# A change to a kernel

A Trainium2 kernel in raw Bass. Each change is traced through the code before it is run; then its result is given, and at the end why.

## The inputs

The reference program's inputs, by name, type and shape:

~~~text
x: float32 [2, 1024, 256]
ctx_1024: float32 [2, 77, 256]
mask_BxS2_bk0: bool [2, 77]
g_xattn: float32 [1]
g_ffn: float32 [1]
L0_xattn_W: float32 [256, 256]
L0_xattn_b: float32 [256]
L0_ffn_w_router: float32 [256, 8]
L0_ffn_fc1_w: float32 [8, 256, 512]
L0_ffn_fc2_w: float32 [8, 256, 256]
L0_ffn_gate_w: float32 [256, 512]
L0_ffn_up_w: float32 [256, 512]
L0_ffn_down_w: float32 [512, 256]
~~~

## The kernel

This version passes the check below. Parts that the changes do not touch are left out, as marked.

~~~python
import concourse.bass as bass
from concourse import mybir
from contextlib import ExitStack
F32 = mybir.dt.float32
F32R = mybir.dt.float32r
BF16 = mybir.dt.bfloat16
U16 = mybir.dt.uint16
I32 = mybir.dt.int32
U8 = mybir.dt.uint8
ALU = mybir.AluOpType
ACT = mybir.ActivationFunctionType
X = mybir.AxisListType.X
P = 128
B, S, D = 2, 1024, 256
J = 77
E, I = 8, 256
F = 512
TOK = B * S
NT = TOK // P
TB = S // P
NG = 8
GT = NT // NG
GN = GT * P
K = D // P
FC = F // P
NS = 4
SN = TOK // NS
ST = SN // P
UNITS = NS * FC
REGION = TOK + P
PAD_ROW = E * REGION
ROW = D + 4
F0, F1, F2, F3 = D // 2, D // 2 + 1, ROW - 2, ROW - 1
N_TILES = (2 * TOK + E * (P - 1)) // P
NOWHERE = 1.0e6
BIG = 1.0e30
EPS = 1e-5
SCH = 6
WCH = 3 * E
CHUNKS = SCH + WCH
SLOTS = 4
LOADS = 8
SMALL = 2 + K + K * E
NH = 2
HT = NT // NH
IN_A = 7
HELD = 2
U0 = UNITS - HELD
MID = tuple(IN_A + 2 * i for i in range(5))
LAST = tuple(range(CHUNKS - 3, CHUNKS))
LATER = {3: 1, 4: 1, 5: 1, 6: 1, 7: 1, 8: 1, 9: 2, 10: 2, 11: 2, 12: 3}
ORDER = list(range(SCH + 8)) + list(range(SCH + 12, CHUNKS)) + list(range(SCH + 8, SCH + 12))
def build(nc, x, ctx_t, ctx_in, mask, small, W_t, chunks, out):
    rows = nc.dram_tensor("rows", [PAD_ROW + P, 2 * ROW], U16).ap()
    halves = rows.rearrange("s (h c) -> (s h) c", h=2)
    parts = nc.dram_tensor("parts", [2 * TOK, D], F32).ap()
    x_v = x.rearrange("b (p t) d -> b p t d", t=TB)
    out_v = out.rearrange("b (p t) d -> b p t d", t=TB)
    parts_v = parts.rearrange("(k g p t) d -> k g p t d", k=2, g=NS, t=ST)
    with ExitStack() as ctx:
        here = [16640]
        def at_byte(name, shape, dt, byte):
            return nc.alloc_sbuf_tensor_at(name, shape, dt, offset=byte)
        def sb(name, shape, dt=F32):
            n = 1
            for d in shape[1:]:
                n *= d
            n *= 2 if dt in (BF16, U16) else 1 if dt is U8 else 4
            h = at_byte(name, shape, dt, here[0])
            here[0] += (n + 31) // 32 * 32
            return h
        def sem(name):
            return ctx.enter_context(nc.semaphore(name))
        ew_hi_at = here[0]
        ew_hi = sb("ew_hi", [P, WCH, 512], F32R)
        ew_lo_at = here[0]
        ew_lo = sb("ew_lo", [P, WCH, 512], F32R)
        sw_at = here[0]
        sw_hi = sb("sw_hi", [P, SCH, 512], F32R)
        sw_lo = sb("sw_lo", [P, SCH, 512], F32R)
        acc = sb("acc", [P, NT, D])
        hrows_at = here[0]
        hwords = sb("hwords", [P, NT + GT, 2 * ROW], U16)
        hrows = hwords[:].bitcast(F32)
        hsplit = hrows.rearrange("p i (k c) -> p i k c", k=K)
        hword = hwords[:].rearrange("p i (k c h) -> p i k c h", k=K, h=2)
        hplane = hwords[:].rearrange("p i (h c) -> p i h c", h=2)
        xt = at_byte("xt", [P, LOADS, K, P], F32, hrows_at)
        xinfo = at_byte("xinfo", [P, LOADS, 4], F32, hrows_at + LOADS * 1024)
        ht_hi_at = here[0]
        ht_hi = sb("ht_hi", [P, K, TOK], F32R)
        ht_lo_at = here[0]
        ht_lo = sb("ht_lo", [P, K, TOK], F32R)
        act = sb("act", [P, 2, 512])
        act_hi_at = here[0]
        act_hi = sb("act_hi", [P, 2, 512], F32R)
        act_lo_at = here[0]
        act_lo = sb("act_lo", [P, 2, 512], F32R)
        sw_raw = at_byte("sw_raw", [P, SCH, 512], F32, sw_at + SCH * 2048)
        ew_raw = at_byte("ew_raw", [P, WCH, 512], F32, ew_lo_at)
        a1 = ew_hi_at + 12 * 2048
        xn = [at_byte(f"xn{i}", [P, GT, D], F32, a1 + 2048 * i) for i in range(2)]
        xt_hi = [at_byte(f"xt_hi{i}", [P, K, GN], F32R, a1 + 4096 + 2048 * i) for i in range(2)]
        xt_lo = [at_byte(f"xt_lo{i}", [P, K, GN], F32R, act_lo_at + 2048 * i) for i in range(2)]
        xp = [at_byte(f"xp{i}", [P, K, GN], F32, a1 + 8192 + 2048 * i) for i in range(2)]
        wt = at_byte("wt", [P, K, D], F32, a1 + 12288)
        wt_hi = at_byte("wt_hi", [P, K, D], F32R, act_hi_at)
        wt_lo = at_byte("wt_lo", [P, K, D], F32R, act_hi_at + 2048)
        y_raw = at_byte("y_raw", [J, B, D], F32, a1 + 14336)
        y_lo = at_byte("y_lo", [J, B, D], F32R, a1 + 14336)
        y_hi = at_byte("y_hi", [J, B, D], F32R, ew_hi_at + 6 * 2048)
        yT = at_byte("yT", [P, K, B * J], F32, a1 + 16384)
        yp = at_byte("yp", [P, K, B * J], F32, a1 + 17664)
        a2 = a1 + 18944
        s_in = [at_byte(f"s_in{i}", [P, GT, J], F32, a2 + 640 * i) for i in range(2)]
        eT_hi = [at_byte(f"eT_hi{i}", [J, GN], F32R, a2 + 1280 + 1024 * i) for i in range(2)]
        eT_lo = [at_byte(f"eT_lo{i}", [J, GN], F32R, ew_hi_at + 7 * 2048 + 1024 * i) for i in range(2)]
        mbias = at_byte("mbias", [P, B, J], F32, a2 + 3328)
        mrow = at_byte("mrow", [P, B, J], U8, a2 + 3968)
        a3 = ew_hi_at + 8 * 2048
        lgx = at_byte("lgx", [P, HT, 2 * E], F32, a3)
        lg = at_byte("lg", [P, HT, E], F32, a3 + 512)
        qa = at_byte("qa", [P, HT, E], F32, a3 + 768)
        oh = at_byte("oh", [P, 2, HT, E], F32, a3 + 1024)
        place = at_byte("place", [P, HT, E], F32, a3 + 1536)
        q = at_byte("q", [P, 2, HT, E], F32, a3 + 1792)
        cmp9 = at_byte("cmp9", [P, N_TILES, E + 1], F32, a3 + 4096)
        cmp9b = at_byte("cmp9b", [P, N_TILES, E + 1], F32, a3 + 4096 + 1408)
        m_xt_hi = at_byte("m_xt_hi", [P, 2, D], F32R, ht_hi_at)
        m_xt_lo = at_byte("m_xt_lo", [P, 2, D], F32R, ht_hi_at + 2048)
        y_out = at_byte("y_out", [P, SLOTS, D], F32, ht_hi_at + 8192)
        low_buf = at_byte("low_buf", [P, NT, D], F32, ew_hi_at)
        high_buf = at_byte("high_buf", [P, NT, D], F32, ew_hi_at + 16384)
        ident = sb("ident", [P, P])
        ones = sb("ones", [P, P], BF16)
        before = sb("before", [P, P], BF16)
        sm = sb("sm", [P, SMALL])
        bcol = sm[:, 2:2 + K]
        wr_raw = sm[:, 2 + K:].rearrange("p (k e) -> p k e", e=E)
        wr = sb("wr", [P, K, 2 * E], F32R)
        tg = sb("tg", [P, 2])
        tgh = sb("tgh", [P, 2])
        half = sb("half", [P, GT * 2])
        st1 = sb("st1", [P, NT, 6])
        mv1 = sb("mv1", [P, NT, 2])
        nm1 = sb("nm1", [P, NT])
        ve1 = sb("ve1", [P, NT])
        rs1 = sb("rs1", [P, NT])
        st2 = sb("st2", [P, NT, 6])
        mv2 = sb("mv2", [P, NT, 2])
        nm2 = sb("nm2", [P, NT])
        ve2 = sb("ve2", [P, NT])
        rs2 = sb("rs2", [P, NT])
        nb2 = sb("nb2", [P, NT])
        s_max = sb("s_max", [P, NT])
        s_sum = sb("s_sum", [P, NT])
        s_inv = sb("s_inv", [P, NT])
        pick = sb("pick", [P, NT, E], BF16)
        mx = sb("mx", [P, 2, NT])
        idx = sb("idx", [P, 2, NT])
        wsm = sb("wsm", [P, 4, NT])
        slotf = sb("slotf", [P, 2, HT])
        slot = sb("slot", [P, NH, 2, HT], I32)
        e_m8 = sb("e_m8", [P, E])
        e_reg = sb("e_reg", [P, E])
        tix = sb("tix", [P, N_TILES])
        e9 = sb("e9", [P, E + 1])
        down3 = sb("down3", [P, SLOTS])
        cnt = sb("cnt", [P, E])
        cnti = sb("cnti", [P, 3, E], I32)
        cum = sb("cum", [P, 5, E])
        turns_f = sb("turns_f", [P, 2, SLOTS])
        turns_i = sb("turns_i", [P, 2, SLOTS], I32)
        turns_n = sb("turns_n", [P, 2, SLOTS], I32)
        t_exp = sb("t_exp", [P, N_TILES])
        t_expm = sb("t_expm", [P, N_TILES])
        t_w = sb("t_w", [P, N_TILES], I32)
        t_off = sb("t_off", [P, N_TILES], I32)
        t_offf = sb("t_offf", [P, N_TILES])
        dst_tmp = sb("dst_tmp", [P, N_TILES])
        dst = sb("dst", [P, N_TILES], I32)
        w_t = sb("w_t", [P, N_TILES])
        pad_rows = sb("pad_rows", [P, ROW])
        assert here[0] <= 229376, here[0]
        bank = [ctx.enter_context(nc.psum_tensor(f"bank{i}", [P, 512], F32)) for i in range(8)]
        GU = ((bank[0], bank[1]), (bank[2], bank[3]))
        BD = ((bank[4], bank[7]), (bank[5], bank[6]), (bank[4], bank[7]), (bank[5], bank[6]))
        BP = (bank[1], bank[7])
        M_H, M_Y, M_A = (bank[2], bank[3]), (bank[4], bank[7]), bank[1]
        names = """const_i const_c const_r const_m stats1 mean1 mean_first var_first rstd_first pre1 rstd1 xn_first xn_ready yp_ps yp_r tanh_g tg_half mask_b wr_h wr_l
            xt_ps xt_h xt_l wt_h wt_l y_h y_l xp_ps xp sc_ps sc_in sc_max sc_exp eT_ps eT_h eT_l mt_ps s_inv resid stats2 mean2 pre2 pow2 rstd2 h_ready h_planes
            hT_ps ht_h ht_l lg_ps lg_read rt picked rank_ps placed wts low_expert w_sign w_tanh fields slots t_expm scattered pads tb tiles_known
            chunk_h chunk_lp chunk_lv gate_ps up_ps sil prod act_h act_l dn_ps dn_added
            xT_h xT_l h1_ps m_sil m_prod aT_ps aT_h aT_l y2_ps y_sb dst_t dst_f w_f
            low_added done last_ps outs""".split()
        s = {n: sem(n) for n in names}
        x_in = [sem(f"x_in{g}") for g in range(NG)]
        small_in, wt_in, yT_in, y_in, mask_in = (sem(n) for n in ("small_in", "wt_in", "yT_in", "y_in", "mask_in"))
        chunk_in = [sem(f"chunk_in{i}") for i in range(CHUNKS // 2)]
        tile_in = [sem(f"tile_in{i}") for i in range(LOADS)]
        info_in = [sem(f"info_in{i}") for i in range(LOADS)]
        part_out = [sem(f"part_out{i}") for i in range(SLOTS)]
        low_in = [sem(f"low_in{g}") for g in range(NS)]
        high_in = [sem(f"high_in{g}") for g in range(NS)]
        def after(eng, name, value):
            if not (isinstance(value, int) and value <= 0):
                eng.wait_ge(s[name], value)
        def bc_mid(ap, n):
            return ap.unsqueeze(1).broadcast_to([ap.shape[0], n, ap.shape[1]])
        def bc_last(ap, n):
            return ap.unsqueeze(2).broadcast_to([ap.shape[0], ap.shape[1], n])
        def at(t3, i):
            return t3[:, bass.ds(i, 1), :].rearrange("p a d -> p (a d)")
        def batch_of(g):
            return g // (NG // B)
        def chunk_bufs(i):
            c = ORDER[i]
            raw_, hi_, lo_ = (sw_raw, sw_hi, sw_lo) if c < SCH else (ew_raw, ew_hi, ew_lo)
            c = c if c < SCH else c - SCH
            return raw_[:, c, :], hi_[:, c, :], lo_[:, c, :]
        def by_pool(i):
            return i < IN_A or i in MID + LAST
        def chunks_at(slot_):
            return 1 if 1 <= slot_ <= IN_A else 0
        def cut_lo(eng, i):
            after(eng, "chunk_h", i + 1)
            raw_, hi_, lo_ = chunk_bufs(i)
            eng.tensor_tensor(out=lo_, in0=raw_, in1=hi_.bitcast(F32), op=ALU.subtract)\
                .then_inc(s["chunk_lp" if by_pool(i) else "chunk_lv"], 1)
        block = ctx.enter_context(nc.Block())
        @block.sync
        def _(sp):
            def load_x(g):
                b, t = g // (NG // B), GT * (g % (NG // B))
                sp.dma_start(acc[:, GT * g:GT * g + GT, :], x_v[b, :, t:t + GT, :]).then_inc(x_in[g], 16)
            sp.dma_start(acc[0:P // 2, 0:GT, :], x_v[0, 0:P // 2, 0:GT, :]).then_inc(x_in[0], 16)
            load_x(1)
            sp.dma_start(sm[:], small).then_inc(small_in, 16)
            sp.dma_start(mrow[:], mask).then_inc(mask_in, 16)
            sp.wait_ge(x_in[0], 32)
            for g in range(2, NG):
                load_x(g)
            for i in range(0, CHUNKS, 2):
                c = ORDER[i]
                to = sw_raw[:, c:c + 2, :] if c < SCH else ew_raw[:, c - SCH:c - SCH + 2, :]
                sp.dma_start(to, chunks[c:c + 2].rearrange("c p n -> p c n")).then_inc(chunk_in[i // 2], 16)
            after(sp, "const_r", 6)
            sp.dma_start(rows[PAD_ROW:PAD_ROW + P, :], pad_rows[:].bitcast(U16)).then_inc(s["pads"], 16)
            after(sp, "tb", 2)
            for e in range(E):
                c = sp.value_load(cnti[0:1, 0, e:e + 1], min_val=0, max_val=TOK)
                sp.dma_start(rows[bass.ds(c + e * REGION, P), :], pad_rows[:].bitcast(U16)).then_inc(s["pads"], 16)
            after(sp, "pads", 16 * (E + 1))
            after(sp, "tiles_known", 3)
            off = [sp.value_load(t_off[0:1, t:t + 1], min_val=0, max_val=2 * PAD_ROW) for t in range(N_TILES)]
            after(sp, "scattered", 16 * 2 * NT)
            for t in range(N_TILES):
                i = t % LOADS
                after(sp, "xT_l", t - LOADS + 1)
                after(sp, "w_f", t - LOADS + 1)
                sp.dma_start_transpose(xt[:, i].bitcast(U16), halves[bass.ds(off[t], 2 * P), 0:D]).then_inc(tile_in[i], 16)
                sp.dma_start(xinfo[:, i, :].rearrange("p (h f) -> p h f", h=2),
                             halves[bass.ds(off[t], 2 * P), D:ROW].bitcast(F32).rearrange("(p h) f -> p h f", h=2))\
                    .then_inc(info_in[i], 16)
            for part, landed, buf in ((0, low_in, low_buf), (1, high_in, high_buf)):
                least = (TOK if part == 0 else 2 * TOK) // P // SLOTS
                n = [sp.value_load(turns_n[0:1, part, p:p + 1], min_val=16 * least, max_val=16 * N_TILES)
                     for p in range(SLOTS)]
                for p in range(SLOTS):
                    sp.wait_ge(part_out[p], n[p])
                for g in range(NS):
                    if g >= 2:
                        sp.wait_ge(landed[g - 2], 16)
                    sp.dma_start(buf[:, ST * g:ST * g + ST, :], parts_v[part, g])\
                        .then_inc(landed[g], 16)
            for g in range(NS - 1):
                after(sp, "done", g + 1)
                b, t = g // (NS // B), ST * (g % (NS // B))
                sp.dma_start(out_v[b, :, t:t + ST, :], acc[:, ST * g:ST * g + ST, :]).then_inc(s["outs"], 16)
            after(sp, "dn_added", TOK // P)
            sp.dma_start(out_v[B - 1, :, TB - 2:TB, :], acc[:, NT - 2:NT, :]).then_inc(s["outs"], 16)
            for p in range(SLOTS):
                sp.wait_ge(part_out[p], 16 * ((N_TILES + SLOTS - 1 - p) // SLOTS))
            after(sp, "outs", 16 * (NS + 1))
        @block.gpsimd
        def _(pool):
            pool.memset(ident[:], 0.0).then_inc(s["const_i"], 1)
            pool.memset(half[:], -0.5).then_inc(s["const_m"], 1)
            pool.wait_ge(s["const_i"], 1)
            pool.affine_select(out=ident[:], in_=ident[:], compare_op=ALU.not_equal, fill=1.0, base=0,
                               pattern=[[-1, P]], channel_multiplier=1).then_inc(s["const_i"], 1)
            pool.wait_ge(s["const_m"], 1)
            pre = {"1": 0, "2": 0}
            def rstd(which, sl, ve, mv, nm, rs):
                n = sl.stop - sl.start
                pool.tensor_scalar(ve[:, sl], mv[:, sl, 1], EPS, None, ALU.add).then_inc(s["pre" + which], 1)
                pool.tensor_scalar(nm[:, sl], mv[:, sl, 0], -1.0, None, ALU.mult).then_inc(s["pre" + which], 1)
                pre[which] += 2
                pool.wait_ge(s["pre" + which], pre[which])
                return pool.tensor_tensor(out=rs[:, sl], in0=ve[:, sl], in1=half[:, 0:n], op=ALU.pow)
            def rstd_first(g0, g1):
                pool.wait_ge(s["mean1"], g1)
                rstd("1", slice(GT * g0, GT * g1), ve1, mv1, nm1, rs1).then_inc(s["rstd1"], g1 - g0)
            def norm_first(g):
                after(pool, "rstd1", g + 1)
                after(pool, "xt_ps", g - 1)
                for j in range(GT):
                    i = GT * g + j
                    pool.tensor_scalar(xn[g % 2][:, j, :], acc[:, i, :], nm1[:, i:i + 1], rs1[:, i:i + 1],
                                       ALU.add, ALU.mult).then_inc(s["xn_ready"], 1)
            def rstd_second(g):
                pool.wait_ge(s["mean2"], g + 1)
                sl = slice(GT * g, GT * g + GT)
                rstd("2", sl, ve2, mv2, nm2, rs2).then_inc(s["pow2"], 1)
                pool.wait_ge(s["pow2"], g + 1)
                pool.tensor_tensor(out=nb2[:, sl], in0=nm2[:, sl], in1=rs2[:, sl], op=ALU.mult).then_inc(s["rstd2"], 1)
            after(pool, "var_first", 1)
            pool.tensor_tensor(out=rs1[:, 0:1], in0=ve1[:, 0:1], in1=half[:, 0:1], op=ALU.pow)\
                .then_inc(s["rstd_first"], 1)
            after(pool, "var_first", 2)
            pool.tensor_tensor(out=rs1[:, 1:GT], in0=ve1[:, 1:GT], in1=half[:, 1:GT], op=ALU.pow)\
                .then_inc(s["rstd1"], 1)
            rstd_first(1, 2)
            pool.memset(ones[:], 1.0).then_inc(s["const_c"], 1)
            norm_first(1)
            rstd_first(2, 3)
            def constants():
                pool.wait_ge(s["const_c"], 1)
                pool.affine_select(out=before[:], in_=ones[:], compare_op=ALU.is_gt, fill=0.0, base=0,
                                   pattern=[[1, P]], channel_multiplier=-1).then_inc(s["const_c"], 1)
                for t_, step_, n_, base_, by_row in ((e_m8, 1, E, -E, 0), (e_reg, REGION, E, 0, 0),
                                                     (tix, 1, N_TILES, 0, 0), (e9, 1, E + 1, 0, 0),
                                                     (down3, -1, SLOTS, SLOTS - 1, 0)):
                    pool.iota(t_[:], pattern=[[step_, n_]], base=base_, channel_multiplier=by_row,
                              allow_small_or_imprecise_dtypes=True).then_inc(s["const_c"], 1)
                pool.iota(hrows[:, 0:NT, F0].rearrange("p (g t) -> p g t", g=NS), pattern=[[SN, NS], [1, ST]], base=0,
                          channel_multiplier=ST, allow_small_or_imprecise_dtypes=True).then_inc(s["const_r"], 1)
                pool.memset(pad_rows[:, 0:F0], 0.0).then_inc(s["const_r"], 1)
                pool.memset(pad_rows[:, F0:F1], NOWHERE).then_inc(s["const_r"], 1)
                pool.memset(pad_rows[:, F1:ROW], 0.0).then_inc(s["const_r"], 3)
            def weight_fields(h):
                sl = slice(HT * h, HT * h + HT)
                after(pool, "tg_half", 2)
                after(pool, "w_tanh", h + 1)
                pool.tensor_scalar(hrows[:, sl, F2], wsm[:, 3, sl], tgh[:, 0:1], tgh[:, 0:1], ALU.mult, ALU.add)\
                    .then_inc(s["fields"], 1)
                pool.tensor_scalar(hrows[:, sl, F3], wsm[:, 3, sl], tgh[:, 1:2], None, ALU.mult)\
                    .then_inc(s["fields"], 1)
            def scatter(h, n0, n1):
                if n0 == 0:
                    after(pool, "fields", 2 * (h + 1))
                    after(pool, "low_expert", h + 1)
                    after(pool, "const_r", 6)
                    after(pool, "slots", h + 1)
                for n in range(n0, n1):
                    k, i = n % 2, n // 2
                    after(pool, "h_planes", 2 * ((HT * h + i) // GT + 1))
                    pool.indirect_dma_start(
                        out=rows, out_offset=bass.IndirectOffsetOnAxis(ap=slot[:, h, k, i:i + 1], axis=0),
                        in_=hwords[:, HT * h + i, :], in_offset=None, bounds_check=PAD_ROW - 1, oob_is_err=False,
                    ).then_inc(s["scattered"], 16)
            done = 0
            for t in range(NG):
                if t + 2 < NG:
                    norm_first(t + 2)
                if 0 <= t - 2:
                    rstd_second(t - 2)
                if t + 3 < NG:
                    rstd_first(t + 3, t + 4)
                if t == 0:
                    constants()
                for i in range(done, done + chunks_at(t - 1)):
                    cut_lo(pool, i)
                done += chunks_at(t - 1)
            for i in range(done, IN_A):
                cut_lo(pool, i)
            weight_fields(0)
            scatter(0, 0, 1)
            rstd_second(NG - 2)
            scatter(0, 1, 3)
            rstd_second(NG - 1)
            scatter(0, 3, 8)
            cut_lo(pool, MID[0])
            scatter(0, 8, 12)
            cut_lo(pool, MID[1])
            scatter(0, 12, 2 * HT)
            cut_lo(pool, MID[2])
            weight_fields(1)
            scatter(1, 0, 6)
            cut_lo(pool, MID[3])
            scatter(1, 6, 11)
            cut_lo(pool, MID[4])
            scatter(1, 11, 2 * HT)
            for i in LAST:
                cut_lo(pool, i)
            for t in range(N_TILES):
                after(pool, "dst_f", t + 1)
                after(pool, "y_sb", t + 1)
                pool.indirect_dma_start(
                    out=parts, out_offset=bass.IndirectOffsetOnAxis(ap=dst[:, t:t + 1], axis=0),
                    in_=y_out[:, t % SLOTS, :], in_offset=None, bounds_check=2 * TOK - 1, oob_is_err=False,
                ).then_inc(part_out[t % SLOTS], 16)
        @block.scalar
        def _(a):
            a.dma_start(acc[P // 2:P, 0:GT, :], x_v[0, P // 2:P, 0:GT, :]).then_inc(x_in[0], 16)
            a.dma_start(wt[:], W_t).then_inc(wt_in, 16)
            a.dma_start(yT[:], ctx_t).then_inc(yT_in, 16)
            a.dma_start(y_raw[:], ctx_in).then_inc(y_in, 16)
            def hi(out_, in_, name):
                return a.activation(out_, in_, ACT.Identity).then_inc(s[name], 1)
            def cut_hi(i):
                a.wait_ge(chunk_in[i // 2], 16)
                if i == IN_A:
                    after(a, "mt_ps", NG)
                if i == CHUNKS - 4:
                    after(a, "tiles_known", 3)
                hi(chunk_bufs(i)[1], chunk_bufs(i)[0], "chunk_h")
            a.wait_ge(small_in, 16)
            a.activation(tg[:], sm[:, 0:2], ACT.Tanh).then_inc(s["tanh_g"], 1)
            hi(wr[:, :, 0:E], wr_raw, "wr_h")
            a.wait_ge(wt_in, 16)
            hi(wt_hi[:], wt[:], "wt_h")
            def cut_context():
                a.wait_ge(y_in, 16)
                after(a, "tanh_g", 1)
                a.activation(y_hi[:], y_raw[:], ACT.Identity, scale=tg[0:J, 0:1]).then_inc(s["y_h"], 1)
            def context_relu():
                after(a, "yp_ps", 1)
                for o in range(K):
                    a.activation(yp[:, o, :], bank[5][:, o * B * J:(o + 1) * B * J], ACT.Relu, bias=bcol[:, o:o + 1])\
                        .then_inc(s["yp_r"], 1)
            def copy_xt(g):
                after(a, "xt_ps", g + 1)
                after(a, "xp_ps", K * (g - 1))
                hi(xt_hi[g % 2][:].rearrange("p k n -> p (k n)"), bank[0][:], "xt_h")
            def project_relu(g):
                after(a, "sc_ps", g - 1)
                for o in range(K):
                    after(a, "xp_ps", K * g + o + 1)
                    a.activation(xp[g % 2][:, o, :], BP[o][:, 0:GN], ACT.Relu, bias=bcol[:, o:o + 1])\
                        .then_inc(s["xp"], 1)
            def softmax_exp(g):
                after(a, "sc_max", g + 1)
                for j in range(GT):
                    i = GT * g + j
                    a.activation(s_in[g % 2][:, j, :], s_in[g % 2][:, j, :], ACT.Exp, bias=s_max[:, i:i + 1],
                                 accum_out=s_sum[:, i:i + 1]).then_inc(s["sc_exp"], 1)
            def copy_eT(g):
                after(a, "eT_ps", g + 1)
                after(a, "mt_ps", g - 1)
                hi(eT_hi[g % 2][:], bank[3][0:J, 0:GN], "eT_h")
            def norm_second(g):
                after(a, "rstd2", g + 1)
                for j in range(GT):
                    i = GT * g + j
                    a.activation(hsplit[:, i + GT, :, 0:P], acc[:, i, :].rearrange("p (k c) -> p k c", k=K), ACT.Identity, bias=nb2[:, i:i + 1],
                                 scale=rs2[:, i:i + 1]).then_inc(s["h_ready"], 1)
            def planes(g):
                after(a, "h_ready", GT * (g + 1))
                after(a, "hT_ps", g)
                after(a, "h_planes", 2 * g)
                i = GT * g
                for h in range(2):
                    a.copy(hplane[:, i:i + GT, h, 0:D].rearrange("p i (k c) -> p i k c", k=K),
                           hword[:, i + GT:i + 2 * GT, :, 0:P, h])\
                        .then_inc(s["h_planes"], 1)
            def turn_h(g):
                after(a, "hT_ps", g + 1)
                hi(ht_hi[:, :, g * GN:(g + 1) * GN], bank[5][:].rearrange("p (k n) -> p k n", k=K), "ht_h")
            def silu(n):
                after(a, "gate_ps", n + 1)
                after(a, "act_l", n - 1)
                a.activation(act[:, n % 2, :], GU[n % 2][0][:], ACT.Silu).then_inc(s["sil"], 1)
            def silu_hi(n):
                after(a, "prod", n + 1)
                after(a, "dn_ps", n - 1)
                hi(act_hi[:, n % 2, :], act[:, n % 2, :], "act_h")
            def weight_tanh(h):
                sl = slice(HT * h, HT * h + HT)
                after(a, "wts", 3 * (h + 1))
                a.activation(wsm[:, 3, sl], wsm[:, 2, sl], ACT.Tanh).then_inc(s["w_tanh"], 1)
            done = 0
            copy_xt(0)
            context_relu()
            cut_context()
            for t in range(NG):
                if 4 <= t:
                    turn_h(t - 4)
                if 0 <= t - 1:
                    softmax_exp(t - 1)
                project_relu(t)
                if t <= 3:
                    copy_xt(t + 1)
                if 0 <= t - 1:
                    copy_eT(t - 1)
                if t == 3:
                    norm_second(0)
                if 4 <= t < NG - 1:
                    copy_xt(t + 1)
                if 4 <= t:
                    norm_second(t - 3)
                for i in range(done, done + chunks_at(t)):
                    cut_hi(i)
                done += chunks_at(t)
            norm_second(NG - 3)
            softmax_exp(NG - 1)
            turn_h(NG - 4)
            planes(0)
            copy_eT(NG - 1)
            weight_tanh(0)
            silu(0)
            turn_h(NG - 3)
            planes(1)
            planes(2)
            planes(3)
            norm_second(NG - 2)
            silu(1)
            silu_hi(0)
            turn_h(NG - 2)
            silu_hi(1)
            norm_second(NG - 1)
            silu(2)
            turn_h(NG - 1)
            silu_hi(2)
            planes(4)
            planes(5)
            i = IN_A
            for n in range(3, U0 - 1):
                if n == 5:
                    weight_tanh(1)
                silu(n)
                more = 3 if n < 6 else 2
                for j in range(i, i + more):
                    cut_hi(j)
                i += more
                silu_hi(n)
                if n == 3:
                    planes(6)
                    planes(7)
            def m_x(t, p):
                a.wait_ge(tile_in[t % LOADS], 16 * (t // LOADS + 1))
                after(a, "h1_ps", t - 1)
                hi(m_xt_hi[:, p, :], xt[:, t % LOADS].rearrange("p k n -> p (k n)"), "xT_h")
            def m_silu(t, p):
                after(a, "h1_ps", t + 1)
                after(a, "aT_ps", t - 1)
                a.activation(act[:, p, 0:I], M_H[p][:, 0:I], ACT.Silu).then_inc(s["m_sil"], 1)
            def m_a(t, p):
                after(a, "aT_ps", t + 1)
                after(a, "y2_ps", t - 1)
                hi(act_hi[:, p, 0:I], M_A[:, 0:I], "aT_h")
            def m_y(t, p):
                after(a, "y2_ps", t + 1)
                after(a, "w_f", t + 1)
                if t >= SLOTS:
                    a.wait_ge(part_out[t % SLOTS], 16 * (t // SLOTS))
                a.activation(y_out[:, t % SLOTS, :], M_Y[p][:, 0:D], ACT.Identity, scale=w_t[:, t:t + 1])\
                    .then_inc(s["y_sb"], 1)
# ... lines 559 to 587 left out
        def _(v):
            TT, TS, STT = v.tensor_tensor, v.tensor_scalar, v.scalar_tensor_tensor
            def lo(out_, in_, hi_, name):
                return TT(out_, in_, hi_.bitcast(F32), ALU.subtract).then_inc(s[name], 1)
            def stats_first(g):
                v.wait_ge(x_in[g], 16 if g else 32)
                for j in range(GT):
                    v.bn_stats(st1[:, GT * g + j, :], acc[:, GT * g + j, :]).then_inc(s["stats1"], 1)
                v.wait_ge(s["stats1"], GT * g + GT)
                for j in range(GT):
                    ins = v.bn_aggr(mv1[:, GT * g + j, :], st1[:, GT * g + j, :])
                ins.then_inc(s["mean1"], 1)
            def softmax_in(g):
                after(v, "sc_ps", g + 1)
                after(v, "eT_ps", g - 1)
                TT(s_in[g % 2][:], bank[2][:, 0:GT * J].rearrange("p (t j) -> p t j", t=GT),
                   bc_mid(mbias[:, batch_of(g), :], GT), ALU.add).then_inc(s["sc_in"], 1)
                after(v, "sc_in", g + 1)
                v.tensor_reduce(s_max[:, GT * g:GT * g + GT], s_in[g % 2][:], X, ALU.max, negate=True)\
                    .then_inc(s["sc_max"], 1)
            def softmax_out(g):
                sl = slice(GT * g, GT * g + GT)
                after(v, "sc_exp", GT * (g + 1))
                v.reciprocal(s_inv[:, sl], s_sum[:, sl]).then_inc(s["s_inv"], 1)
            def residual(g):
                after(v, "mt_ps", g + 1)
                after(v, "s_inv", g + 1)
                for j in range(GT):
                    i = GT * g + j
                    STT(out=acc[:, i, :], in0=bank[4][:, j * D:j * D + D], scalar=s_inv[:, i:i + 1], in1=acc[:, i, :],
                        op0=ALU.mult, op1=ALU.add).then_inc(s["resid"], 1)
            def stats_second(g):
                for j in range(GT):
                    after(v, "resid", GT * g + j + 1)
                    v.bn_stats(st2[:, GT * g + j, :], acc[:, GT * g + j, :]).then_inc(s["stats2"], 1)
                after(v, "stats2", GT * g + GT)
                for j in range(GT):
                    ins = v.bn_aggr(mv2[:, GT * g + j, :], st2[:, GT * g + j, :])
                ins.then_inc(s["mean2"], 1)
            def turn_x(g):
                after(v, "xt_h", g + 1)
                lo(xt_lo[g % 2][:].rearrange("p k n -> p (k n)"), bank[0][:],
                   xt_hi[g % 2][:].rearrange("p k n -> p (k n)"), "xt_l")
            def turn_e(g):
                after(v, "eT_h", g + 1)
                lo(eT_lo[g % 2][:], bank[3][0:J, 0:GN], eT_hi[g % 2][:], "eT_l")
            def turn_h(g):
                after(v, "ht_h", g + 1)
                sl = slice(g * GN, (g + 1) * GN)
                lo(ht_lo[:, :, sl], bank[5][:].rearrange("p (k n) -> p k n", k=K), ht_hi[:, :, sl], "ht_l")
            def product(n):
                after(v, "sil", n + 1)
                after(v, "up_ps", n + 1)
                if n // FC < NS - 1:
                    TT(act[:, n % 2, :], act[:, n % 2, :], GU[n % 2][1][:], ALU.mult).then_inc(s["prod"], 1)
                else:
                    STT(out=act[:, n % 2, :], in0=act[:, n % 2, :], scalar=tg[:, 1:2], in1=GU[n % 2][1][:],
                        op0=ALU.mult, op1=ALU.mult).then_inc(s["prod"], 1)
            def product_lo(n):
                after(v, "act_h", n + 1)
                after(v, "dn_ps", n - 1)
                lo(act_lo[:, n % 2, :], act[:, n % 2, :], act_hi[:, n % 2, :], "act_l")
            def add_down(g):
                after(v, "dn_ps", FC * g + FC if g < NS - 1 else 0)
                for j in range(ST):
                    i = ST * g + j
                    down_ = BD[g][j // 2][:, (j % 2) * D:(j % 2) * D + D]
                    if g < NS - 1:
                        STT(out=acc[:, i, :], in0=down_, scalar=tg[:, 1:2], in1=acc[:, i, :],
                            op0=ALU.mult, op1=ALU.add).then_inc(s["dn_added"], 1)
                    else:
                        after(v, "last_ps", j // 2 + 1)
                        TT(acc[:, i, :], acc[:, i, :], down_, ALU.add).then_inc(s["dn_added"], 1)
            v.wait_ge(x_in[0], 32)
            for j in range(GT):
# ... lines 663 to 665 left out
                after(v, "mean1" if j == GT - 1 else "mean_first", 1)
                TS(ve1[:, j:j + 1], mv1[:, j, 1:2], EPS, None, ALU.add).then_inc(s["var_first"], 1)
            after(v, "rstd_first", 1)
            for j in range(GT):
# ... lines 670 to 678 left out
            v.wait_ge(mask_in, 16)
            TS(mbias[:], mrow[:], -BIG, None, ALU.mult).then_inc(s["mask_b"], 1)
            after(v, "wr_h", 1)
            lo(wr[:, :, E:2 * E], wr_raw, wr[:, :, 0:E], "wr_l")
            after(v, "tanh_g", 1)
            TS(tgh[:, 0:1], tg[:, 1:2], 0.5, None, ALU.mult).then_inc(s["tg_half"], 1)
            TS(tgh[:, 1:2], tg[:, 1:2], -1.0 / TOK, None, ALU.mult).then_inc(s["tg_half"], 1)
            stats_first(3)
            n = {"rt": 0, "tb": 0}
            def then(ins, name="rt"):
                ins.then_inc(s[name], 1)
                n[name] += 1
                v.wait_ge(s[name], n[name])
            def read_logits(h):
                after(v, "lg_ps", (NG // NH) * (h + 1))
                lp = bank[6][:, HT * h * 2 * E:HT * (h + 1) * 2 * E].rearrange("p (t e) -> p t e", e=2 * E)
                v.tensor_copy(lgx[:], lp).then_inc(s["lg_read"], 1)
            def top(h, k):
                sl = slice(HT * h, HT * h + HT)
                then(v.tensor_reduce(mx[:, k, sl], lg[:], X, ALU.max))
                then(TT(qa[:], lg[:], bc_last(mx[:, k, sl], E), ALU.is_equal))
                then(TT(qa[:], qa[:], bc_mid(e_m8[:], HT), ALU.mult))
                then(v.tensor_reduce(idx[:, k, sl], qa[:], X, ALU.min))
                then(TT(oh[:, k], bc_mid(e_m8[:], HT), bc_last(idx[:, k, sl], E), ALU.is_equal))
            def first_choice(h):
                after(v, "lg_read", h + 1)
                then(TT(lg[:], lgx[:, :, 0:E], lgx[:, :, E:2 * E], ALU.add))
                top(h, 0)
            def second_choice(h):
                sl = slice(HT * h, HT * h + HT)
                then(STT(out=lg[:], in0=oh[:, 0], scalar=-BIG, in1=lg[:], op0=ALU.mult, op1=ALU.add))
                top(h, 1)
                TT(pick[:, sl, :], oh[:, 0], oh[:, 1], ALU.add).then_inc(s["picked"], 1)
            def weigh(h):
                sl = slice(HT * h, HT * h + HT)
                after(v, "picked", h + 1)
                TT(wsm[:, 0, sl], idx[:, 0, sl], idx[:, 1, sl], ALU.is_lt).then_inc(s["wts"], 1)
                TT(wsm[:, 1, sl], mx[:, 0, sl], mx[:, 1, sl], ALU.subtract).then_inc(s["wts"], 1)
                TT(hrows[:, sl, F1], idx[:, 0, sl], idx[:, 1, sl], ALU.min).then_inc(s["low_expert"], 1)
                after(v, "wts", 3 * h + 2)
                STT(out=wsm[:, 2, sl], in0=wsm[:, 0, sl], scalar=-0.5, in1=wsm[:, 1, sl], op0=ALU.add, op1=ALU.mult)\
                    .then_inc(s["wts"], 1)
            def slots(h, ps):
                after(v, "rank_ps", h + 1)
                rk = ps[:, 0:HT * E].rearrange("p (t e) -> p t e", e=E)
                TT(place[:], rk, bc_mid(e_reg[:], HT), ALU.add).then_inc(s["placed"], 1)
                after(v, "placed", h + 1)
                then(TT(q[:].rearrange("p k t e -> p k (t e)"), oh[:].rearrange("p k t e -> p k (t e)"),
                        bc_mid(place[:].rearrange("p t e -> p (t e)"), 2), ALU.mult))
                then(v.tensor_reduce(slotf[:], q[:], X, ALU.add))
                v.tensor_copy(slot[:, h], slotf[:]).then_inc(s["slots"], 1)
            def cut_later(u):
                mine = [i for i in range(IN_A, CHUNKS) if i not in MID + LAST]
                first = sum(m for w, m in LATER.items() if w < u)
                for i in mine[first:first + LATER.get(u, 0)]:
                    cut_lo(v, i)
                    after(v, "chunk_lv", mine.index(i) + 1)
# ... lines 736 to 796 left out
            slots(1, bank[5])
            v.tensor_copy(cnt[:], bank[5][:, HT * E:(HT + 1) * E]).then_inc(s["tb"], 1)
            product_lo(4)
            product(5)
# ... lines 801 to 805 left out
            then(v.tensor_copy(cnti[:, 0, :], cnt[:]), "tb")
            then(TS(cnti[:, 1, :], cnt[:], float(P - 1), None, ALU.add), "tb")
            then(TS(cnti[:, 2, :], cnti[:, 1, :], 7, None, ALU.arith_shift_right), "tb")
            then(v.tensor_copy(cum[:, 0, :], cnti[:, 2, :]), "tb")
            product(6)
# ... lines 811 to 814 left out
            for k in range(2):
                TS(turns_f[:, k, :], down3[:], cum[:, 3, E - 2 + k:E - 1 + k], None, ALU.add).then_inc(s["tb"], 1)
            n["tb"] += 2
            product_lo(6)
# ... lines 819 to 823 left out
            then(v.tensor_reduce(t_exp[:], cmp9[:, :, 0:E], X, ALU.add), "tb")
            TS(t_w[:], t_exp[:], float(E - 1), None, ALU.min).then_inc(s["tiles_known"], 1)
            TS(t_expm[:], t_exp[:], -float(E), None, ALU.add).then_inc(s["t_expm"], 1)
            then(TT(cum[:, 4, :], cum[:, 3, :], cum[:, 0, :], ALU.subtract), "tb")
            product(7)
            then(STT(out=cum[:, 2, :], in0=cum[:, 4, :], scalar=-float(P), in1=e_reg[:], op0=ALU.mult, op1=ALU.add), "tb")
            v.memset(cmp9b[:, :, E], float(PAD_ROW)).then_inc(s["tb"], 1)
            n["tb"] += 1
            then(STT(out=cmp9b[:, :, 0:E], in0=bc_last(tix[:], E), scalar=float(P), in1=bc_mid(cum[:, 2, :], N_TILES),
# ... lines 833 to 837 left out
            then(v.tensor_reduce(t_offf[:], cmp9b[:], X, ALU.add), "tb")
            TS(t_off[:], t_offf[:], 2.0, None, ALU.mult).then_inc(s["tiles_known"], 1)
            for u in range(8, U0 - 1):
                product(u)
# ... lines 842 to 845 left out
            def m_x(t, p):
                after(v, "xT_h", t + 1)
                lo(m_xt_lo[:, p, :], xt[:, t % LOADS].rearrange("p k n -> p (k n)"), m_xt_hi[:, p, :], "xT_l")
            def m_dst(t):
                i = t % LOADS
                v.wait_ge(info_in[i], 16 * (t // LOADS + 1))
                after(v, "t_expm", 1)
                TS(dst_tmp[:, t:t + 1], xinfo[:, i, 1:2], t_expm[:, t:t + 1], float(TOK),
                   ALU.not_equal, ALU.mult).then_inc(s["dst_t"], 1)
                after(v, "dst_t", t + 1)
                TT(dst[:, t:t + 1], dst_tmp[:, t:t + 1], xinfo[:, i, 0:1], ALU.add).then_inc(s["dst_f"], 1)
                STT(out=w_t[:, t:t + 1], in0=dst_tmp[:, t:t + 1], scalar=xinfo[:, i, 3:4],
                    in1=xinfo[:, i, 2:3], op0=ALU.mult, op1=ALU.add).then_inc(s["w_f"], 1)
            def m_prod(t, p):
                after(v, "m_sil", t + 1)
                TT(act[:, p, 0:I], act[:, p, 0:I], M_H[p][:, I:2 * I], ALU.mult).then_inc(s["m_prod"], 1)
            def m_a(t, p):
                after(v, "aT_h", t + 1)
                lo(act_lo[:, p, 0:I], M_A[:, 0:I], act_hi[:, p, 0:I], "aT_l")
# ... lines 865 to 884 left out
            def add_low(g):
                sl = slice(ST * g, ST * g + ST)
                v.wait_ge(low_in[g], 16)
                after(v, "dn_added", ST * min(g + 1, NS - 1))
                TT(acc[:, sl, :], acc[:, sl, :], low_buf[:, sl, :], ALU.add).then_inc(s["low_added"], 1)
            def add_high(g):
                sl = slice(ST * g, ST * g + ST)
                v.wait_ge(high_in[g], 16)
                after(v, "low_added", g + 1)
                TT(acc[:, sl, :], acc[:, sl, :], high_buf[:, sl, :], ALU.add).then_inc(s["done"], 1)
# ... lines 895 to 909 left out
        def _(pe):
            both = lambda h, l, *ix: (h[ix], l[ix])
            full_ = slice(None)
            def mm3(ps, lhs, rhs, n, first=True, last=True, lone=True):
                i, total, ins = 0, 3 * n, None
                for k in range(n):
                    (lh, ll), (rh, rl) = lhs(k), rhs(k)
                    for a, b in ((lh, rh), (lh, rl), (ll, rh)):
                        ins = pe.matmul(ps, a, b, start=first and i == 0, stop=last and i == total - 1,
                                        skip_group_check=not lone)
                        i += 1
                return ins
            def project_context():
                pe.wait_ge(wt_in, 16)
                pe.wait_ge(yT_in, 16)
                for o in range(K):
                    for k in range(K):
                        ins = pe.matmul(bank[5][:, o * B * J:(o + 1) * B * J], wt[:, k, o * P:o * P + P], yT[:, k, :],
                                        start=k == 0, stop=k == K - 1)
                ins.then_inc(s["yp_ps"], 1)
            def turn_x(g):
                after(pe, "xn_ready", GT * g)
                after(pe, "xt_l", g)
                for j in range(GT):
                    if g == 0:
                        after(pe, "xn_first", j + 1)
                    for k in range(K):
                        ins = pe.transpose(bank[0][:, k * GN + j * P:k * GN + j * P + P],
                                           xn[g % 2][:, j, k * P:(k + 1) * P], ident[:])
                ins.then_inc(s["xt_ps"], 1)
# ... lines 940 to 952 left out
            def scores(g):
                after(pe, "xp", K * (g + 1))
                after(pe, "yp_r", K)
                after(pe, "sc_in", g)
                b = batch_of(g)
                for j in range(GT):
                    for k in range(K):
                        ins = pe.matmul(bank[2][:, j * J:(j + 1) * J], xp[g % 2][:, k, j * P:j * P + P],
                                        yp[:, k, b * J:(b + 1) * J], start=k == 0, stop=k == K - 1)
                ins.then_inc(s["sc_ps"], 1)
            def turn_e(g):
                after(pe, "sc_exp", GT * (g + 1))
                after(pe, "eT_l", g)
                for j in range(GT):
                    ins = pe.transpose(bank[3][0:J, j * P:(j + 1) * P], s_in[g % 2][:, j, :], ident[:])
                ins.then_inc(s["eT_ps"], 1)
            def matched(g):
                after(pe, "y_l", 1)
                after(pe, "eT_l", g + 1)
                after(pe, "resid", GT * g)
                b = batch_of(g)
                for j in range(GT):
                    ins = mm3(bank[4][:, j * D:j * D + D],
                              lambda k: both(eT_hi[g % 2], eT_lo[g % 2], full_, slice(j * P, j * P + P)),
                              lambda k: both(y_hi, y_lo, full_, b, full_), 1)
                ins.then_inc(s["mt_ps"], 1)
            def turn_h(g):
                after(pe, "h_ready", GT * (g + 1))
                after(pe, "yp_r", K)
                after(pe, "ht_l", g)
                for k in range(K):
                    for j in range(GT):
                        ins = pe.transpose(bank[5][:, k * GN + j * P:k * GN + j * P + P],
                                           hsplit[:, GT * g + GT + j, k, 0:P], ident[:])
                ins.then_inc(s["hT_ps"], 1)
            def router(g):
                after(pe, "ht_l", g + 1)
                for j in range(GT):
                    i = GT * g + j
                    at_ = i * 2 * E
                    for k in range(K):
                        pe.matmul(bank[6][:, at_:at_ + 2 * E], ht_hi[:, k, i * P:(i + 1) * P], wr[:, k, :],
                                  start=k == 0, stop=False, skip_group_check=True)
                        ins = pe.matmul(bank[6][:, at_:at_ + E], ht_lo[:, k, i * P:(i + 1) * P], wr[:, k, 0:E],
                                        start=False, stop=k == K - 1, skip_group_check=True)
                ins.then_inc(s["lg_ps"], 1)
            def rank_in_tile(h, ps):
                here_ = HT * h
                pe.matmul(ps[:, 0:HT * E], before[:], pick[:, here_:here_ + HT, :].rearrange("p t e -> p (t e)"),
                          start=True, stop=False, skip_group_check=True)
            def rank_past(h, ps, j):
                t0, t1 = max(0, j + 1 - HT * h), HT + 1 if h == NH - 1 else HT
                return pe.matmul(ps[:, t0 * E:t1 * E].rearrange("p (t e) -> p t e", e=E), ones[:],
                                 bc_mid(pick[:, j, :], t1 - t0), start=False, stop=t1 == t0 + 1, skip_group_check=True)
            def rank_first(ps):
                after(pe, "picked", 1)
                rank_in_tile(0, ps)
                for j in range(HT - 1):
                    ins = rank_past(0, ps, j)
                ins.then_inc(s["rank_ps"], 1)
            def shared_in(ps, n, c, name):
                g, f = n // FC, n % FC
                mm3(ps[:], lambda k: both(sw_hi, sw_lo, full_, c + k, slice(f * P, f * P + P)),
                    lambda k: both(ht_hi, ht_lo, full_, k, slice(g * SN, (g + 1) * SN)), K).then_inc(s[name], 1)
            def gate(n):
                after(pe, "ht_l", (SN // GN) * (n // FC + 1))
                after(pe, "chunk_lp", 4)
                after(pe, "prod", n - 1)
                shared_in(GU[n % 2][0], n, 0, "gate_ps")
            def up(n):
                shared_in(GU[n % 2][1], n, 2, "up_ps")
            def gate_up(n):
                gate(n)
                up(n)
# ... lines 1027 to 1063 left out
            def down_may_write(g, f):
                if f == 0 and g == 1:
                    after(pe, "tb", 1)
                elif f == 0:
                    after(pe, "dn_added", ST * (g - 1))
            def down(n):
                g, f = n // FC, n % FC
                after(pe, "chunk_lp", SCH)
                after(pe, "act_l", n + 1)
                down_may_write(g, f)
                for j in range(ST):
                    ins = mm3(BD[g][j // 2][:, (j % 2) * D:(j % 2) * D + D],
                              lambda k: both(act_hi, act_lo, full_, n % 2, slice(j * P, j * P + P)),
                              lambda k: both(sw_hi, sw_lo, full_, 4 + f // 2, slice((f % 2) * D, (f % 2) * D + D)),
                              1, first=f == 0 and j % 2 == 0, last=g < NS - 1 and f == FC - 1, lone=False)
                if n < UNITS - 1:
                    ins.then_inc(s["dn_ps"], 1)
            def add_high():
                pe.wait_ge(high_in[NS - 1], 16)
                for j in range(ST):
                    ins = pe.matmul(BD[NS - 1][j // 2][:, (j % 2) * D:(j % 2) * D + D], ident[:],
                                    high_buf[:, ST * (NS - 1) + j, :], start=False, stop=True, skip_group_check=True)
                    if j % 2 == 1:
                        ins.then_inc(s["last_ps"], 1)
# ... lines 1088 to 1141 left out
            def expert_of(t):
                return nc.values_load(t_w[0:1, bass.ds(t, 1)], engines=(mybir.EngineType.PE,), min_val=0,
                                      max_val=E - 1, skip_runtime_bounds_check_because="t_w is held to 0..E-1")
            def weights(e, c, lo_, hi_):
                return tuple(at(w, 3 * e + c)[:, lo_:hi_] for w in (ew_hi, ew_lo))
            def m_up(t, p, e):
                after(pe, "xT_l", t + 1)
                after(pe, "m_prod", t - 1)
                mm3(M_H[p][:], lambda k: both(m_xt_hi, m_xt_lo, full_, p, slice(k * P, k * P + P)),
                    lambda k: weights(e, k, 0, 512), K).then_inc(s["h1_ps"], 1)
            def m_turn_a(t, p):
                after(pe, "m_prod", t + 1)
                after(pe, "aT_l", t)
                for k in range(K):
                    ins = pe.transpose(M_A[:, k * P:(k + 1) * P], act[:, p, k * P:(k + 1) * P], ident[:])
                ins.then_inc(s["aT_ps"], 1)
            def m_down(t, p, e):
                after(pe, "aT_l", t + 1)
                after(pe, "y_sb", t - 1)
                mm3(M_Y[p][:, 0:D], lambda k: both(act_hi, act_lo, full_, p, slice(k * P, k * P + P)),
                    lambda k: weights(e, 2, k * D, k * D + D), K).then_inc(s["y2_ps"], 1)
# ... lines 1163 to 1198 left out
def kernel(**inputs):
# ... lines 1200 to 1203 left out
    get = lambda name: _np.ascontiguousarray(inputs[name])
    nc = _bacc.Bacc("TRN2", target_bir_lowering=False, num_devices=1)
    ctx = get("ctx_1024")
    by_part = lambda a: a.reshape(a.shape[0] // P, P, -1).transpose(1, 0, 2)
    small = _np.concatenate([
        _np.broadcast_to(get("g_xattn").reshape(1, 1), (P, 1)), _np.broadcast_to(get("g_ffn").reshape(1, 1), (P, 1)),
        get("L0_xattn_b").reshape(K, P).T, by_part(get("L0_ffn_w_router")).reshape(P, K * E)], axis=1)
    up = lambda a: a.reshape(-1, P, 512)
    down = lambda a: a.reshape(-1, 2, P, D).transpose(0, 2, 1, 3).reshape(-1, P, 512)
    fc1, fc2 = get("L0_ffn_fc1_w"), get("L0_ffn_fc2_w")
    ew = _np.concatenate([fc1.reshape(E, K, P, 512), down(fc2).reshape(E, 1, P, 512)], axis=1).reshape(WCH, P, 512)
    arrays = {
        "x": get("x"),
        "ctx_t": by_part(ctx.transpose(2, 0, 1).reshape(D, B * J)),
        "ctx": ctx.transpose(1, 0, 2),
        "mask": _np.broadcast_to(get("mask_BxS2_bk0")[None], (P, B, J)),
        "small": small,
        "W_t": by_part(get("L0_xattn_W").T),
# ... lines 1222 to 1224 left out
    args = [nc.dram_tensor(name, a.shape, _mybir.dt.from_np(a.dtype), kind="ExternalInput").ap()
            for name, a in arrays.items()]
    args.append(nc.dram_tensor("out_0", (2, 1024, 256), _mybir.dt.float32, kind="ExternalOutput").ap())
# ... lines 1228 to 1231 left out
~~~

## The check

Each version is built for the chip and then run in the instruction-level simulator with its race detector on. The run must end, and the outputs must be finite and agree with the reference within bounds. A version can fail by a data race, a semaphore race, a deadlock, NaN or inf, wrong values, a read of memory that it has not written, or a refusal by the build. The simulator fills memory that was never written with NaN and refuses most reads of bytes that still belong to an earlier tile.

## Change 1, to the kernel above

~~~diff
--- before.py
+++ after.py
@@ -29,8 +29,8 @@
 UNITS = NS * FC
 REGION = TOK + P
 PAD_ROW = E * REGION
-ROW = D + 4
-F0, F1, F2, F3 = D // 2, D // 2 + 1, ROW - 2, ROW - 1
+ROW = D + 8
+F0, F1, F2, F3 = (D // 2 + i for i in range(4))
 N_TILES = (2 * TOK + E * (P - 1)) // P
 NOWHERE = 1.0e6
 BIG = 1.0e30
@@ -259,8 +259,8 @@
                 after(sp, "xT_l", t - LOADS + 1)
                 after(sp, "w_f", t - LOADS + 1)
                 sp.dma_start_transpose(xt[:, i].bitcast(U16), halves[bass.ds(off[t], 2 * P), 0:D]).then_inc(tile_in[i], 16)
-                sp.dma_start(xinfo[:, i, :].rearrange("p (h f) -> p h f", h=2),
-                             halves[bass.ds(off[t], 2 * P), D:ROW].bitcast(F32).rearrange("(p h) f -> p h f", h=2))\
+                sp.dma_start(xinfo[:, i, :], halves[bass.ds(off[t], 2 * P), D:ROW].bitcast(F32)
+                             .rearrange("(p h) f -> p h f", h=2)[:, 0, :])\
                     .then_inc(info_in[i], 16)
             for part, landed, buf in ((0, low_in, low_buf), (1, high_in, high_buf)):
                 least = (TOK if part == 0 else 2 * TOK) // P // SLOTS
@@ -356,8 +356,8 @@
                     k, i = n % 2, n // 2
                     after(pool, "h_planes", 2 * ((HT * h + i) // GT + 1))
                     pool.indirect_dma_start(
-                        out=rows, out_offset=bass.IndirectOffsetOnAxis(ap=slot[:, h, k, i:i + 1], axis=0),
-                        in_=hwords[:, HT * h + i, :], in_offset=None, bounds_check=PAD_ROW - 1, oob_is_err=False,
+                        out=rows[:, 0:2 * ROW - 8], out_offset=bass.IndirectOffsetOnAxis(ap=slot[:, h, k, i:i + 1], axis=0),
+                        in_=hwords[:, HT * h + i, 0:2 * ROW - 8], in_offset=None, bounds_check=PAD_ROW - 1, oob_is_err=False,
                     ).then_inc(s["scattered"], 16)
             done = 0
             for t in range(NG):
~~~

### Trace

1. Hunks in order.
 - Constants: `ROW` goes from 260 to 264 fp32. `F0..F3` become 128, 129, 130, 131. This reshapes `rows`, `halves`, `hwords`, `hrows`, `hsplit`, `hword`, `hplane` and `pad_rows`.
 - The `xinfo` load takes four fp32 from half 0 instead of two from each half; semaphore `info_in[i]`.
 - The scatter writes `rows[:, 0:520]` from `hwords[..., 0:520]`; semaphore `scattered`.

2. Space. The start is 16640. ew_hi and ew_lo give 114944, sw_hi and sw_lo 139520, acc 155904. `hwords` is 18·528·2 = 19008 bytes, giving 174912. ht_hi and ht_lo give 207680, and the three act buffers 219968. ident, ones and before reach 220992; sm through half 221312; st1 through rs1 222016; st2 through s_inv 222976; pick through slot 223936; e_m8 through turns_n 224640. The eight N_TILES = 39 buffers at 160 bytes reach 225920, and `pad_rows` (1056) ends at 226976. The limit is 229376, so the assertion holds.

3. Do the planes now run over the fields? `hsplit` has c = 132, so `norm_second` writes fp32 0..127 and 132..259. `hplane` has c = 264 uint16, so `planes` writes 0..255 and 264..519, which are fp32 0..127 and 132..259. Fields sit at fp32 128..131, uint16 256..263. For g = 0, `planes` writes rows 0..1 from rows 2..3; for g = 3, rows 6..7 from 8..9; for g = 7, rows 14..15 from 16..17. No field column is touched in any of them, so the fields may be written at any time relative to ACT's `norm_second` and `planes`.

4. Does moving F2 and F3 create an overlap between Pool and Vector? Pool writes column 128 by iota and columns 130 and 131 in `weight_fields`; Vector writes column 129 with `hrows[:, sl, F1]`. These are four distinct words. `scatter` waits for `fields` at 2(h+1), `low_expert` at h+1, `const_r` at 6 and `h_planes`: the same producers under the same names.

5. Is every byte that the scatter reads written? It reads uint16 0..519: plane 0..255, fields 256..263, plane 264..519. The spare tail 520..527 has no writer in `hwords`, and `0:2 * ROW - 8` stops at 520, leaving it out. Source and destination are both 520 wide.

6. Is the scatter's row step still right? `rows[:, 0:520]` keeps a tensor row of 528, while its second dimension is 520. An index such as slot 2176 must land at 2176·528. If the row step were formed from the sliced width, it would land at 2176·520, misplacing data. The Trainium skill does not say how this offset is formed. The access pattern itself carries a step of 528 along axis 0, the axis named, with offset zero. Nothing printed replaces that step by 520. This stays the one open risk, and `bounds_check=PAD_ROW - 1` still counts rows.

7. What is read back? `halves[..., D:ROW]` is 8 uint16, four fp32, over 256 half rows. Rearranged it is [128, 2, 4], and `[:, 0, :]` gives [128, 4], matching `xinfo[:, i, :]`. With an even start row, h = 0 is half 0, holding columns F0..F3. `t_off` is `t_offf` times 2, so starts are even. `m_dst` reads 0 as token, 1 as low expert, 2 and 3 as the weight terms: the old order. The unwritten tail of half 1 in DRAM is not read.

8. Transposing load: `0:D` of both halves covers uint16 0..255 and 264..519 of each slot, exactly the two planes that were scattered. The half pitch is now 528 bytes. The Trainium skill's page "DMA: Bandwidth & Descriptors" asks for a 2-byte dtype, a partition dimension that is a multiple of 16 and a 32-byte-aligned SBUF destination. There are 256 rows, and `hrows_at` = 155904 = 32·4872, with 1024 bytes per slot. The conditions hold for t = 0, for t = 20 (slot 4) and for t = 38 (slot 6).

9. Pads: memsets cover 0..127, 128 and 129..263, the whole of `ROW`. The bitcast gives 528 uint16, the width of `rows`. A pad row yields NOWHERE as token and zero elsewhere, so `dst` still falls out of bounds. Pad DMAs begin at row c of each region, past the real slots, so they do not meet the scatter.

10. Overlays and waits: `xt` takes 8192 bytes and `xinfo` 128 after it, inside the 19008 of `hwords`. Loads still wait for `scattered` at 512 (32 DMAs at 16 each). `tile_in` and `info_in` still rise 16 per tile, with slot reuse behind `xT_l` and `w_f`. No count changes.

11. Weighing: layout, fields, pads and reads agree, and no ordering changed. The riskiest new access is the indirect write into a column slice of `rows`; it closes on the slice keeping the 528-element step of axis 0. The forecast is a pass, with wrong values as the remainder if that step is taken from the slice width.

Verdict before the run: it passes the check (chance of passing: 82 in 100).

### Result

The version was refused by the build.

~~~text
AssertionError: indirect_dma_start: the indexed AP [[528, 17536], [1, 520]] (in_ when in_offset is given, out when out_offset is given) must be contiguous. The chip reads each indexed row at base + index * (product of the sizes after the offset axis) and ignores the AP's strides. Index a contiguous view instead, for example flatten the tensor and multiply the indices by the real row stride.
  line 1228, in kernel: build(nc, *args)
  line 285, in build: @block.gpsimd
  line 378, in _: scatter(0, 0, 1)
  line 358, in scatter: pool.indirect_dma_start(
~~~

## Trying a fix

Step 6 names the place of this fault but closes it the wrong way: the message's `[1, 520]` is the new slice width, while the access pattern's 528 is ignored, so index 2176 would land at 2176·520. A repair needs 528-wide scatter rows, hence a written tail 520..527 in `hwords`, which step 5 found unwritten.

~~~diff
--- before.py
+++ after.py
@@ -338,5 +338,6 @@
                 pool.memset(pad_rows[:, 0:F0], 0.0).then_inc(s["const_r"], 1)
                 pool.memset(pad_rows[:, F0:F1], NOWHERE).then_inc(s["const_r"], 1)
-                pool.memset(pad_rows[:, F1:ROW], 0.0).then_inc(s["const_r"], 3)
+                pool.memset(pad_rows[:, F1:ROW], 0.0).then_inc(s["const_r"], 2)
+                pool.memset(hrows[:, 0:NT, ROW - 4:ROW], 0.0).then_inc(s["const_r"], 1)
             def weight_fields(h):
                 sl = slice(HT * h, HT * h + HT)
@@ -357,6 +358,6 @@
                     after(pool, "h_planes", 2 * ((HT * h + i) // GT + 1))
                     pool.indirect_dma_start(
-                        out=rows[:, 0:2 * ROW - 8], out_offset=bass.IndirectOffsetOnAxis(ap=slot[:, h, k, i:i + 1], axis=0),
-                        in_=hwords[:, HT * h + i, 0:2 * ROW - 8], in_offset=None, bounds_check=PAD_ROW - 1, oob_is_err=False,
+                        out=rows, out_offset=bass.IndirectOffsetOnAxis(ap=slot[:, h, k, i:i + 1], axis=0),
+                        in_=hwords[:, HT * h + i, :], in_offset=None, bounds_check=PAD_ROW - 1, oob_is_err=False,
                     ).then_inc(s["scattered"], 16)
             done = 0
~~~

The indexed pattern becomes [[528, 17536], [1, 528]], which is contiguous. The new memset fills fp32 260..263 of rows 0..15, columns that neither `norm_second` nor `planes` touches. `const_r` still totals 6, now 1 + 1 + 1 + 2 + 1, and `scatter` waits for all of it before reading. No buffer grows. The remaining risk is a second fault behind the build refusal, in the 528-byte half pitch or the `xinfo` view; both look sound. Chance of passing: 88 in 100.

The patched version passed the check.

The run confirms the patched lines together; the patched version was not run on a chip. It cures the fault: the indexed view is whole again, and the new memset fills the added tail. It gives up the narrowed scatter, so each row also moves the four spare fp32, but keeps the joined fields and the single-half `xinfo` load. The try was too strict in saying that a repair needs 528-wide scatter rows: the message also offers a flattened view with the indices multiplied by the real row stride. Sync's wait for `const_r` at 6 now also covers that memset, which its pad writes do not need.

## Why change 1 failed

The rule comes from the message: the indexed AP of an indirect DMA must be contiguous, because a row is found from the index and the product of the sizes after the offset axis, whatever stride the AP carries. Before the change the scatter indexed all of `rows`, whose width and pitch were both `2 * ROW` = 520, so the product and the pitch agreed.

On a chip. The build refuses this version, so no program exists and nothing reaches a chip.

The trace in hindsight. Step 6 went wrong. It asked the right question, whether the row step is "formed from the sliced width", then leaned on "Nothing printed replaces that step by 520" and took it that the indirect DMA honours the AP's stride. Step 11 repeated this as "it closes on the slice keeping the 528-element step". No printed line supported that assumption.

The printed code showed that the sliced width and the pitch differ by 8 elements. It also showed that the earlier call indexed whole `rows`, so that form gave no evidence for a strided indexed view. For this builder, the contiguity rule was first shown by the message.

Step 5 is right that the slice leaves out the unwritten tail 520 to 527. The space sum to 226976, the plane and field columns, and the `scattered` total of 512 recount correctly.

To carry over. When a change narrows the indexed side of an `indirect_dma_start` to a column slice, compare the product of the sizes after the offset axis with the real row pitch; if they differ, the AP is not contiguous and the build refuses it. When padding is added to such rows and the scatter copies it, check that the full-width source has a writer for the padding.
